# A change to a kernel

A Trainium2 kernel in raw Bass. Each change is traced through the code before it is run; then its result is given, and at the end why.

## The inputs

The reference program's inputs, by name, type and shape:

~~~text
L0_attn_a_x: float32 [1, 1024, 512]
L0_attn_a_wq: float32 [512, 512]
L0_attn_a_wk: float32 [512, 512]
L0_attn_a_wv: float32 [512, 512]
L0_attn_a_wo: float32 [512, 512]
L0_attn_b_Wq: float32 [4096, 512]
L0_attn_b_Wk: float32 [1024, 512]
L0_attn_b_Wv: float32 [1024, 512]
L0_attn_b_Wo: float32 [512, 4096]
L0_attn_b_q_norm_w: float32 [128]
L0_attn_b_k_norm_w: float32 [128]
L0_ffn_W_base: float32 [512, 512]
L0_ffn_b_base: float32 [512]
L0_ffn_W_router: float32 [8, 512]
L0_ffn_lora_A: float32 [8, 16, 512]
L0_ffn_lora_B: float32 [8, 512, 16]
~~~

## The kernel

This version passes the check below. Parts that the changes do not touch are left out, as marked.

~~~python
from contextlib import ExitStack
import numpy as np
import concourse.bass as bass
from concourse import mybir
F32 = mybir.dt.float32
F32R = mybir.dt.float32r
BF16 = mybir.dt.bfloat16
U32 = mybir.dt.uint32
ALU = mybir.AluOpType
ACT = mybir.ActivationFunctionType
AX = mybir.AxisListType
P = 128
T = 1024
C = 512
NT = T // P
KC = C // P
W = 512
LN_EPS = 1e-5
HA, DA = 32, 16
GA = 4
NGA = HA // GA
HB, KVB, DB = 32, 8, 128
GB = HB // KVB
RMS_EPS = 1e-6
NE, NR = 8, 16
ER = NE * NR
# ... lines 27 to 32 left out
def three_pass(pe, out, lhs, rhs, start, stop):
    (lh, ll), (rh, rl) = lhs, rhs
    pe.matmul(out, lh, rh, start=start, stop=False)
    pe.matmul(out, lh, rl, start=False, stop=False)
    return pe.matmul(out, ll, rh, start=False, stop=stop)
# ... lines 38 to 41 left out
                   "rows_out", "rows_turned", "recip_done", "heads_out", "v4_ready")
def take_stats(dve, stats, x, i):
# ... lines 44 to 55 stand in the diff
        for k, (src, _, _) in enumerate(self.pieces):
            sp.dma_start(self.raw[k][:, :], src).then_inc(self.raw_in[k if self.apart else 0], 16)
    def split_high(self, act, first=0, end=None):
        for k in list(range(len(self.pieces)))[first:end]:
            if self.apart:
                act.wait_ge(self.raw_in[k], 16)
            elif k == 0:
                act.wait_ge(self.raw_in[0], 16 * len(self.pieces))
            act.copy(self.pieces[k][1], self.raw[k][:, :]).then_inc(self.w_high, 1)
    def split_low(self, pool, first=0, end=None):
        for k in list(range(len(self.pieces)))[first:end]:
            _, high, low = self.pieces[k]
            pool.wait_ge(self.w_high, k + 1)
            pool.tensor_tensor(low, self.raw[k][:, :], high.bitcast(F32), ALU.subtract).then_inc(self.w_low, 1)
class LayerNorm:
    def __init__(self, nc, ctx, own, tag, x, xt_h, xt_l, const, ps, banks=(4, 5, 6), stats=None, xn=None):
        def sb(name, shape, dt=F32):
            return own.enter_context(nc.sbuf_tensor(f"{tag}_{name}", shape, dt))
        def sem(name):
            return ctx.enter_context(nc.semaphore(f"{tag}_{name}"))
        self.x, self.xt_h, self.xt_l, self.const = x, xt_h, xt_l, const
        self.stats_given = stats is not None
        self.bank = [ps[:, b, :] for b in banks]
# ... lines 79 to 82 left out
        self.xn = xn if xn is not None else sb("xn", [P, len(banks), C])
# ... lines 84 to 88 left out
        self.low_done = sem("low_done")
    def on_vector(self, dve, x_in=()):
        x, xn, mean_var, rstd = self.x, self.xn, self.mean_var, self.rstd
# ... lines 92 to 119 left out
    def turn(self, pe, i):
        pe.wait_ge(self.xn_ready, i + 1)
        nb = len(self.bank)
        if i >= nb:
            pe.wait_ge(self.low_done, i - nb + 1)
        for k in range(KC):
            last = pe.transpose(self.bank[i % nb][:, k * P:(k + 1) * P], self.xn[:, i % nb, k * P:(k + 1) * P],
                                self.const["ident"][:, :])
        last.then_inc(self.transposed, 1)
# ... lines 129 to 132 left out
class TileNorm:
    def __init__(self, nc, ctx, own, tag, x, xn, xt, bank, const):
        def sb(name, shape):
            return own.enter_context(nc.sbuf_tensor(f"{tag}_{name}", shape, F32))
        def sem(name):
            return ctx.enter_context(nc.semaphore(f"{tag}_{name}"))
        self.x, self.xn, self.xt, self.bank, self.const = x, xn, xt, bank, const
# ... lines 140 to 148 left out
        self.low_done = sem("low_done")
    def moments(self, dve, i):
        b = i % 2
        dve.bn_stats(self.stats[:, b, :], self.x[:, i, :]).then_inc(self.measured, 1)
        dve.wait_ge(self.measured, 3 * i + 1)
        dve.bn_aggr(self.mean_var[:, b, :], self.stats[:, b, :]).then_inc(self.measured, 1)
        dve.wait_ge(self.measured, 3 * i + 2)
        dve.tensor_scalar(self.var_eps[:, b:b + 1], self.mean_var[:, b, 1:2], LN_EPS, None, ALU.add).then_inc(self.measured, 1)
    def invert(self, pool, i):
        b = i % 2
        pool.wait_ge(self.measured, 3 * i + 3)
        pool.tensor_tensor(self.rstd[:, b:b + 1], self.var_eps[:, b:b + 1], self.const["neg_half"][:, 0:1],
                           ALU.pow).then_inc(self.inverted, 1)
    def centre(self, dve, i):
        b = i % 2
        dve.wait_ge(self.inverted, i + 1)
        if i:
# ... lines 166 to 175 stand in the diff
    def high(self, act, i):
        act.wait_ge(self.turned, i + 1)
        act.copy(self.xt(i)[0], self.bank.rearrange("p (k t) -> p k t", k=KC)).then_inc(self.high_done, 1)
    def low(self, dve, i):
        h, l = self.xt(i)
        dve.wait_ge(self.high_done, i + 1)
        dve.tensor_tensor(l, self.bank.rearrange("p (k t) -> p k t", k=KC), h.bitcast(F32),
                          ALU.subtract).then_inc(self.low_done, 1)
class TileFeedForward:
    N = C + ER + NE
    NA = ER + NE
    NH = 256
    def __init__(self, nc, ctx, own, tag, x, norm, weights, w, wb, banks, const):
        def sb(name, shape, dt=F32):
            return own.enter_context(nc.sbuf_tensor(f"{tag}_{name}", shape, dt))
        def sem(name):
            return ctx.enter_context(nc.semaphore(f"{tag}_{name}"))
        self.x, self.norm, self.weights, self.w, self.wb, self.const = x, norm, weights, w, wb, const
# ... lines 194 to 209 left out
        self.hid_out = sem("hid_out")
# ... lines 211 to 217 left out
        self.ht_low = sem("ht_low")
        self.summed = sem("summed")
        self.biased = sem("biased")
        self.added = sem("added")
    def load_bias(self, sp, bias_dram):
        sp.dma_start(self.bias[:, :], bias_dram.partition_broadcast(P)).then_inc(self.b_in, 16)
    def hidden(self, pe, i):
        N, NH = self.N, self.NH
# ... lines 226 to 241 left out
    def rank(self, dve, i):
        b = i % 2
        dve.wait_ge(self.hid_out, i + 1)
        if i >= 2:
            dve.wait_ge(self.gated, i - 1)
        dve.max(self.top[:, b, :], self.hid[:, b, ER:self.NA]).then_inc(self.ranked, 1)
        dve.wait_ge(self.ranked, 2 * i + 1)
        dve.max_index(self.top_i[:, b, :], self.top[:, b, :], self.hid[:, b, ER:self.NA]).then_inc(self.ranked, 1)
    def weigh(self, act, i):
        b = i % 2
        act.wait_ge(self.ranked, 2 * i + 1)
        act.activation(self.gap_e[:, b:b + 1], self.top[:, b, 0:1], ACT.Exp, bias=self.top[:, b, 1:2],
                       scale=-1.0).then_inc(self.exp_done, 1)
    def divide(self, dve, i):
        b = i % 2
        e, s = self.gap_e[:, b:b + 1], self.gap_s[:, b:b + 1]
        w0, w1 = self.w_top[:, b, 0:1], self.w_top[:, b, 1:2]
        dve.wait_ge(self.ranked, 2 * i + 2)
        dve.tensor_copy(self.top_f[:, b, :], self.top_i[:, b, 0:2]).then_inc(self.divided, 1)
        dve.wait_ge(self.exp_done, i + 1)
        dve.tensor_scalar(s, e, 1.0 / SCALING, 1.0 / SCALING, ALU.mult, ALU.add).then_inc(self.divided, 1)
        dve.wait_ge(self.divided, 4 * i + 2)
        dve.reciprocal(w0, s).then_inc(self.divided, 1)
        dve.wait_ge(self.divided, 4 * i + 3)
        dve.tensor_tensor(w1, e, w0, ALU.mult).then_inc(self.divided, 1)
    def route(self, pool, i):
        b = i % 2
        pool.wait_ge(self.divided, 4 * i + 4)
        if i >= 2:
            pool.wait_ge(self.hw_turned, i - 1)
        w = self.w_top[:, b, :]
        iota = self.const["iota"][:, :]
        pool.tensor_scalar(self.sel[:, b, :], iota, self.top_f[:, b, 0:1], w[:, 0:1], ALU.is_equal, ALU.mult).then_inc(self.step, 1)
        pool.tensor_scalar(self.w_e[:, b, :], iota, self.top_f[:, b, 1:2], w[:, 1:2], ALU.is_equal, ALU.mult).then_inc(self.step, 1)
        pool.wait_ge(self.step, 3 * i + 2)
        pool.tensor_tensor(self.w_e[:, b, :], self.w_e[:, b, :], self.sel[:, b, :], ALU.add).then_inc(self.step, 1)
        pool.wait_ge(self.step, 3 * i + 3)
        pool.tensor_tensor(self.hw[:, b, :].rearrange("p (e r) -> p e r", e=NE),
                           self.hid[:, b, 0:ER].rearrange("p (e r) -> p e r", e=NE),
                           self.w_e[:, b, :].unsqueeze(2).to_broadcast([P, NE, NR]), ALU.mult).then_inc(self.gated, 1)
    def main(self, pe, i):
        nb = len(self.main_banks)
        if i >= nb:
            pe.wait_ge(self.added, i - nb + 1)
        h, l = self.norm.xt(i)
# ... lines 287 to 296 stand in the diff
        if i:
            act.wait_ge(self.summed, i)
        act.copy(self.ht_h[:, :], self.hw_bank[:, 0:P]).then_inc(self.ht_high, 1)
    def low_weighted(self, dve, i):
        dve.wait_ge(self.ht_high, i + 1)
        dve.tensor_tensor(self.ht_l[:, :], self.hw_bank[:, 0:P], self.ht_h[:, :].bitcast(F32),
                          ALU.subtract).then_inc(self.ht_low, 1)
    def finish(self, pe, i):
        pe.wait_ge(self.ht_low, i + 1)
        if i == 0:
            pe.wait_ge(self.weights.w_low, KC + 1)
        three_pass(pe, self.main_banks[i % len(self.main_banks)], (self.ht_h[:, :], self.ht_l[:, :]), self.wb,
                   False, True).then_inc(self.summed, 1)
    def offset(self, pool, i):
        pool.wait_ge(self.norm.centred, i + 1)
        if i == 0:
            pool.wait_ge(self.b_in, 16)
        pool.tensor_tensor(self.x[:, i, :], self.x[:, i, :], self.bias[:, :], ALU.add).then_inc(self.biased, 1)
    def add(self, dve, i):
        dve.wait_ge(self.summed, i + 1)
        dve.wait_ge(self.biased, i + 1)
        dve.tensor_tensor(self.x[:, i, :], self.main_banks[i % len(self.main_banks)], self.x[:, i, :],
                          ALU.add).then_inc(self.added, 1)
        dve.wait_ge(self.added, i + 1)
# ... lines 321 to 328 left out
class FirstMaxima:
    BANKS = (0, 1, 2, 3, 4, 5)
    def __init__(self, nc, ctx, own, credited, const, ps, parts_dram):
        def sb(name, shape, dt=F32):
            return own.enter_context(nc.sbuf_tensor(f"ra_{name}", shape, dt))
        def sem(name):
            return ctx.enter_context(nc.semaphore(f"ra_{name}"))
        self.credited, self.const, self.ps, self.parts_dram = credited, const, ps, parts_dram
# ... lines 337 to 403 left out
    def split_max(self, dve, start=1, pieces_done=None):
        link = self.credited["link"]
        dve.wait_ge(self.credited["piece_max"], 1 + len(A_FIRST) if pieces_done is None else pieces_done)
# ... lines 407 to 416 left out
                          ALU.subtract).then_inc(link, 1)
    def take_max(self, dve):
# ... lines 419 to 425 stand in the diff
        def sb(name, shape, dt=F32):
            return own.enter_context(nc.sbuf_tensor(f"pa_{name}", shape, dt))
# ... lines 428 to 434 stand in the diff
        rot_done = sem("rot_done")
        high_done = sem("high_done")
        rest1_done = sem("rest1_done")
        mid_done = sem("mid_done")
        low_done = sem("low_done")
# ... lines 440 to 442 left out
        stored = [sem(f"stored{b}") for b in range(2)]
        block = own.enter_context(nc.Block())
        def take_part(eng, copy, done, i, a):
            n = 3 * i + a
# ... lines 447 to 453 stand in the diff
            start_at_one(sp, first.credited)
            for h in range(NT // 2):
                sp.wait_ge(staged_dve, 2 * (h + 1))
                sp.wait_ge(staged_act, 4 * (h + 1))
                for a in range(3):
# ... lines 459 to 465 stand in the diff
                sides = (0, 1) if h + 1 < NT // 2 else (0,)
                first.load_rows(sp, 0, h, sides)
                first.load_rows(sp, 1, h, sides)
            first.store_max(sp)
            sp.wait_ge(first.max_in[0], 16 * A_PARTS)
            sp.wait_ge(first.loaded[1], 16 * 2 * len(A_TERMS) * (NT // 2))
        @block.gpsimd
        def _(pool):
            norm.on_pool(pool)
            weights.split_low(pool)
            pool.wait_ge(weights.w_low, KC)
            first.make_ones(pool)
        @block.tensor
        def _(pe):
            def project(i):
# ... lines 481 to 484 left out
                pe.wait_ge(norm.low_done, 1 if i == 0 else NT)
# ... lines 486 to 496 left out
            def turn(i):
                pe.wait_ge(low_done, i + 1)
                for a in range(3):
                    n = 3 * i + a
                    if a == 2:
                        pe.wait_ge(staged_dve, i + 1)
                    elif i >= 1:
                        pe.wait_ge(staged_act, 2 * i - 1 + a)
                    for m in range(2 * KC):
                        last = pe.transpose(ps[:, 6 + n % 2, m * 64:(m + 1) * 64].bitcast(BF16),
                                            part[:, i % 2, a, m * P:(m + 1) * P], const["ident_bf"][:, :])
                    last.then_inc(transposed, 1)
# ... lines 509 to 552 left out
        def _(dve):
            norm.on_vector(dve, x_in)
            first.prepare(dve)
            for i in range(NT):
# ... lines 557 to 574 left out
                dve.tensor_tensor(part[:, i % 2, 2, :], rot[:, i % 2, :], part[:, i % 2, 1, :],
                                  ALU.subtract).then_inc(low_done, 1)
# ... lines 577 to 579 left out
            first.take_max(dve)
A_SETS = [("edge", 0, 0), ("rest", 0, 2), ("full", 1, 0), ("full", 1, 2), ("edge", 1, 4), ("rest", 1, 6)]
A_STEPS = [(k, h) for k, (kind, _, _) in enumerate(A_SETS) for h in (range(0, GA, 2) if kind == "rest" else range(GA))]
A_SET_END = [max(t for t, (k, _) in enumerate(A_STEPS) if k == n) for n in range(len(A_SETS))]
def blocks_a(k):
    kind, _, j = A_SETS[k]
# ... lines 586 to 592 stand in the diff
    S = len(A_STEPS)
# ... lines 594 to 603 left out
    with ExitStack() as own:
        def sb(name, shape, dt=F32):
            return own.enter_context(nc.sbuf_tensor(f"ra_{name}", shape, dt))
        q_st = first.q_st + [sb(f"q_st{b}", [P, GA, T], BF16) for b in range(2, A_BUFS)]
        k_st = first.k_st + [sb(f"k_st{b}", [P, GA, T], BF16) for b in range(2, A_BUFS)]
        v4 = [sb(f"v4{b}", [P, NT, GA, 32]) for b in range(2)]
        pt = [sb("pt0", [P, GA, 2 * W]), sb("pt1", [P, GA, 2 * W]), spare.rearrange("p (h n) -> p h n", h=GA)]
        mask, part_max, max_part, max_rows = first.mask, first.part_max, first.max_part, first.max_rows
# ... lines 612 to 618 stand in the diff
        loaded, max_in = first.loaded, first.max_in
# ... lines 620 to 650 left out
        def _(sp):
            def load(b, group):
                rows = [parts_dram[a].rearrange("(n g h d) t -> n g d h t", n=2, g=NGA, h=GA) for a in range(A_PARTS)]
                for s, (qa, ka) in enumerate(A_TERMS):
                    at = slice(s * DA, (s + 1) * DA)
                    for dst, n, a in ((q_st[b], 0, qa), (k_st[b], 1, ka)):
                        src = rows[a][n, group]
                        sp.dma_start(dst[at, :, :], src).then_inc(loaded[b], 16)
            def load_wo(k):
                sp.dma_start(wo_raw[:, k % 2, :], wo_dram[k * P:(k + 1) * P, :]).then_inc(wo_in[k], 16)
# ... lines 661 to 666 left out
            for g in range(NGA - 1):
                if g + 2 < NGA:
                    sp.wait_ge(scored, count(S, max(0, g - 1), 0))
                    load((g + 2) % A_BUFS, g + 2)
# ... lines 671 to 674 left out
                sp.wait_ge(max_in[b], 16 * A_PARTS * (NGA // A_BUFS))
# ... lines 676 to 681 stand in the diff
                pool.memset(v4[b][:, :, :, DA + 1:32], 0.0).then_inc(v4_zeroed, 1)
# ... lines 683 to 694 left out
            for k in range(KC):
                pool.wait_ge(wo_in[k], 16)
                pool.tensor_copy(wo_h[:, k, :], wo_raw[:, k % 2, :]).then_inc(wo_high, 1)
                pool.wait_ge(wo_high, k + 1)
                pool.tensor_tensor(wo_l[:, k, :], wo_raw[:, k % 2, :], wo_h[:, k, :].bitcast(F32),
                                   ALU.subtract).then_inc(wo_low, 1)
        @block.tensor
        def _(pe):
# ... lines 703 to 832 left out
def ffn_block(nc, ctx, tag, norm, weights, weights_made, x, xt_h, xt_l, w_h, w_l, wb_h, wb_l, const, ps, bias_dram, stats=None, out_dram=None):
    def sem(name):
        return ctx.enter_context(nc.semaphore(f"{tag}_{name}"))
    N = C + ER + NE
    NA = ER + NE
    NH = 256
    with ExitStack() as own:
        def sb(name, shape, dt=F32):
            return own.enter_context(nc.sbuf_tensor(f"{tag}_{name}", shape, dt))
# ... lines 842 to 857 left out
        hid_out = sem("hid_out")
# ... lines 859 to 863 left out
        ht_low = sem("ht_low")
        summed = sem("summed")
        biased = sem("biased")
        added = sem("added")
        stored = sem("stored")
# ... lines 869 to 1010 left out
def turned_in(t, s):
    u, j = (t - 1, s - 2) if s >= 2 else (t - 2, s + B_SLOTS - 2)
    return (u, j) if 0 <= u < B_STEPS and j <= u % NT else None
def mixed_in(t, s):
    u, j = (t - 1, s - 4) if s >= 4 else (t - 2, s + B_SLOTS - 4)
    return (u, j) if 0 <= u < B_STEPS and j <= u % NT else None
# ... lines 1017 to 1045 stand in the diff
        wqkv_dram, wo_dram = ins["wqkv"], ins["wbo"]
        wo_h, wo_l = wo[:, 0, :, :], wo[:, 1, :, :]
        xt_h = sb("xt_h", [P, KC, T], F32R)
# ... lines 1049 to 1055 stand in the diff
        kt_l = sb("kt_l", [P, PAD + 2 * T], F32R)
        v_h = sb("v_h", [P, VR, DB], F32R)
# ... lines 1058 to 1069 left out
        o_raw = sb("o_raw", [P, GB * P])
        o_h = sb("o_h", [P, GB * P], F32R)
        o_l = sb("o_l", [P, GB * P], F32R)
        raw_in = [sem(f"raw_in{k}") for k in range(KC)]
# ... lines 1074 to 1091 left out
        emptied = sem("emptied")
# ... lines 1093 to 1095 left out
        o_low = sem("o_low")
        out_done = sem("out_done")
# ... lines 1098 to 1116 stand in the diff
        o_projected = sem("o_projected")
        o_added = sem("o_added")
        block = own.enter_context(nc.Block())
        def turn_output(pe, i):
# ... lines 1121 to 1135 stand in the diff
            if i:
# ... lines 1137 to 1153 stand in the diff
        def score_columns(i, c):
            k0, k1 = key_spans(i)[c]
            return (P, 2 * P) if k1 - k0 == P else (0, k1 - k0)
        @block.sync
        def _(sp):
            def load(n, g, k, of_output):
                if n >= KC:
                    sp.wait_ge(split, n - KC + 1)
                if of_output:
# ... lines 1163 to 1170 stand in the diff
                for k in range(KC):
                    load(2 * KC * g + KC + k, g, k, True)
        @block.gpsimd
        def _(pool):
            def split_low(n, of_output):
                k = n % KC
                high, low = (wo_h, wo_l) if of_output else (w_h, w_l)
                src = raw[:, k, 0:C] if of_output else raw[:, k, :]
                pool.wait_ge(split_high, n + 1)
                pool.tensor_tensor(low[:, k, :], src, high[:, k, :].bitcast(F32), ALU.subtract).then_inc(split, 1)
            def step(t):
                for s in range(B_SLOTS):
                    if s == 4 and 0 <= t - 2 < B_STEPS:
# ... lines 1184 to 1186 left out
                        pool.tensor_copy(o_h[:, :], o_raw[:, :]).then_inc(o_high, 1)
                        pool.wait_ge(o_high, t - 1)
                        pool.tensor_tensor(o_l[:, :], o_raw[:, :], o_h[:, :].bitcast(F32), ALU.subtract).then_inc(o_low, 1)
# ... lines 1190 to 1194 left out
                    if i == 2 and s < KC and 0 <= g < KVB:
                        split_low(2 * KC * g + KC + s, True)
# ... lines 1197 to 1213 stand in the diff
                if m == 0:
                    f_weights.split_low(pool, 2, KC)
                if m == 1:
                    f_weights.split_low(pool, KC)
                if m >= LEAD - 2:
                    step(m - LEAD)
        @block.tensor
        def _(pe):
            def project(t, k):
                i = t % NT
                cols = slice(i * P, (i + 1) * P)
                if k == 0 and t >= 1:
# ... lines 1226 to 1234 stand in the diff
                           (w_h[:, k, 0:NQ], w_l[:, k, 0:NQ]), k == 0, k == KC - 1)
# ... lines 1236 to 1243 stand in the diff
                for h in range(GB):
                    pe.transpose(ring_bank("q", t)[:, h * P:(h + 1) * P], nat[:, h, :], const["ident"][:, :])
                ring_free("k", t)
                pe.transpose(ring_bank("k", t)[:, 0:P], nat[:, GB, :], const["ident"][:, :]).then_inc(qk_turned, 1)
# ... lines 1248 to 1258 stand in the diff
                three_pass(pe, ps[:, n % 2, 0:k1 - k0], (qt_h[:, t % 2, h, :], qt_l[:, t % 2, h, :]),
                           (kt_h[:, at + k0:at + k1], kt_l[:, at + k0:at + k1]), True, True).then_inc(scored, 1)
            def turn(u, j):
                if j == 0:
                    pe.wait_ge(normed, GB * (u + 1))
                ring_free("p", u, j)
                for h in range(GB):
                    last = pe.transpose(ring_bank("p", u, j)[:, h * P:(h + 1) * P], prob[:, u % 2, h, j * P:(j + 1) * P],
                                        const["ident"][:, :])
                last.then_inc(turned, 1)
            def mix(u, j):
                i, n = u % NT, blocks_before(u) + j
                if j == 0:
# ... lines 1272 to 1279 stand in the diff
            def project_out(u):
                pe.wait_ge(o_low, u + 1)
# ... lines 1282 to 1288 left out
            def step(t):
                for s in range(B_SLOTS):
# ... lines 1291 to 1294 left out
                    if turned_in(t, s):
                        turn(*turned_in(t, s))
                    if s < KC and 0 <= t + 2 < B_STEPS:
                        project(t + 2, s)
                    if mixed_in(t, s):
                        mix(*mixed_in(t, s))
# ... lines 1301 to 1321 stand in the diff
            for m in range(-1, LEAD + B_STEPS + 2):
                middle(m)
                if m >= LEAD - 2:
                    step(m - LEAD)
        @block.scalar
        def _(act):
            def split_high_of(n, of_output):
                k = n % KC
                high = wo_h if of_output else w_h
                src = raw[:, k, 0:C] if of_output else raw[:, k, :]
                act.wait_ge(raw_in[k], 16 * (n // KC + 1))
                act.copy(high[:, k, :], src).then_inc(split_high, 1)
# ... lines 1334 to 1339 left out
            def squares_of(t):
# ... lines 1341 to 1345 left out
                for h in range(GB + 1):
                    src = ps[:, 2, h * P:(h + 1) * P] if h < GB else ps[:, 3, 0:DB]
# ... lines 1348 to 1362 left out
            def step(t):
                for s in range(B_SLOTS):
# ... lines 1365 to 1368 left out
                    if taken_in(t, s) is not None:
# ... lines 1370 to 1373 left out
                        act.copy(o_raw[:, :], ps[:, 7, :]).then_inc(o_out, 1)
# ... lines 1375 to 1390 left out
                        split_high_of(2 * KC * (g + 1) + s - 2, False)
            def middle(m):
# ... lines 1393 to 1405 stand in the diff
                    split_high_of(m - 2, False)
            for m in range(-1, LEAD + B_STEPS + 2):
                middle(m)
                if m in (-1, 0):
                    f_weights.split_high(act, 2 * m + 2, 2 * m + 4)
# ... lines 1411 to 1415 left out
        def _(dve):
# ... lines 1417 to 1463 left out
            for part in (kt_h, kt_l):
                last = dve.tensor_scalar(part[:, 0:PAD], const["rel"][:, 0:PAD], 0.0, None, ALU.mult)
# ... lines 1466 to 1473 stand in the diff
                    if 0 <= t < B_STEPS and score_piece(t % NT, s):
# ... lines 1475 to 1483 left out
                    if s == 5 and 0 <= t + 2 < B_STEPS:
                        dve.wait_ge(squared, t + 3)
                        dve.scalar_tensor_tensor(ms_eps[:, t % 2, :], sq_sum[:, t % 2, :], DB * RMS_EPS,
                                                 slope_sq[:, (t + 2) // NT, :], ALU.add, ALU.mult).then_inc(ms_ready, 1)
                    if s == 6 and 0 <= t + 2 < B_STEPS:
                        scale_qk(t + 2)
                    if s == 7 and 0 <= t - 2 < B_STEPS:
# ... lines 1491 to 1523 stand in the diff
                    step(m - LEAD)
def hybrid_layer_kernel(nc, ins, out_dram):
    with ExitStack() as ctx:
        def sb(name, shape, dt=F32):
            return ctx.enter_context(nc.sbuf_tensor(name, shape, dt))
        x = sb("x", [P, NT, C])
        const = {
            "ident": sb("ident", [P, P]),
            "ident_bf": sb("ident_bf", [P, P], BF16),
            "rel": sb("rel", [P, T]),
            "trig": sb("trig", [P, NT, 4]),
            "slopes": sb("slopes", [P, HB]),
# ... lines 1536 to 1539 left out
        ps = ctx.enter_context(nc.psum_tensor("ps", [P, 8, W], F32))
        parts_dram = [nc.dram_tensor(f"parts{a}", [2 * C, T], BF16, kind="Internal").ap() for a in range(3)]
        x_in = [ctx.enter_context(nc.semaphore(f"x_in{share}")) for share in range(4)]
        loaded = ctx.enter_context(nc.semaphore("const_loaded"))
        made = ctx.enter_context(nc.semaphore("const_made"))
        def allocate(own, tag, w_drams):
            def room(name, shape):
                return [own.enter_context(nc.sbuf_tensor(f"{tag}_{name}_{part}", shape, F32R)) for part in "hl"]
            xt = room("xt", [P, KC, T])
            parts, pieces = [], []
            for m, dram in enumerate(w_drams):
                rows, n = dram.shape
                high, low = room(f"w{m}", [P, rows // P, n])
# ... lines 1553 to 1555 left out
        a_credited = {n: ctx.enter_context(nc.semaphore(f"ra_{n}")) for n in ROTARY_CREDITED}
        def ffn(own, tag):
            xt, parts, pieces = allocate(own, tag, [ins["wf"], ins["wb"]])
            weights = Weights(nc, ctx, own, tag, pieces)
            norm = LayerNorm(nc, ctx, own, f"{tag}n", x, *xt, const, ps)
            return lambda out: ffn_block(nc, ctx, tag, norm, weights, False, x, *xt, *parts, const, ps, ins["bf"], None, out)
        with ExitStack() as rotary:
            prob = rotary.enter_context(nc.sbuf_tensor("prob", [P, 2, GB, T], F32))
# ... lines 1564 to 1569 stand in the diff
                v_all = held.enter_context(nc.sbuf_tensor("v_all", [P, NT, C], F32))
                first = FirstMaxima(nc, ctx, held, a_credited, const, ps, parts_dram)
                w_norm2 = first.rows[:, 3, 0:4 * DB].bitcast(F32).rearrange("p (n d) -> p n d", n=2)
                with ExitStack() as own:
                    xt_l = own.enter_context(nc.sbuf_tensor("a_xt_l", [P, KC, T], F32R))
                    w_h, w_l = [own.enter_context(nc.sbuf_tensor(f"a_w_{part}", [P, KC, 3 * C], F32R)) for part in "hl"]
                    pieces = [(ins["wa"][k * P:(k + 1) * P, :], w_h[:, k, :], w_l[:, k, :]) for k in range(KC)]
                    weights = Weights(nc, ctx, own, "a", pieces, apart=True, raw=first.raw_weights())
                    norm = LayerNorm(nc, ctx, own, "an", x, xt_h, xt_l, const, ps, banks=(6, 7),
                                     xn=spare[:, 3 * 2 * C:3 * 2 * C + 2 * C].rearrange("p (b n) -> p b n", b=2))
                    with nc.Block() as block:
                        @block.sync
                        def _(sp):
                            for name in ("ident", "rel", "trig", "slopes", "iota"):
                                sp.dma_start(const[name][:], ins[name]).then_inc(loaded, 16)
                            sp.dma_start(w_norm2[:, :, :], ins["w_norm"].partition_broadcast(P)).then_inc(loaded, 16)
                            for i in range(NT):
                                sp.dma_start(x[:, i, :], ins["x"][i * P:(i + 1) * P, :]).then_inc(x_in[i * len(x_in) // NT], 16)
# ... lines 1588 to 1590 left out
                        def _(dve):
                            dve.memset(const["neg_half"][:, :], -0.5)
                            dve.wait_ge(loaded, 16 * 6)
                            dve.tensor_copy(const["ident_bf"][:, :], const["ident"][:, :])
# ... lines 1595 to 1604 stand in the diff
    p = np.arange(P, dtype=np.float32)[:, None]
# ... lines 1606 to 1643 left out
    ins = {n: nc.dram_tensor(f"in_{n}", a.shape, mybir.dt.from_np(a.dtype), kind="ExternalInput").ap()
           for n, a in arrays.items()}
# ... lines 1646 to 1649 left out
~~~

## The check

Each version is built for the chip and then run in the instruction-level simulator with its race detector on. The run must end, and the outputs must be finite and agree with the reference within bounds. A version can fail by a data race, a semaphore race, a deadlock, NaN or inf, wrong values, a read of memory that it has not written, or a refusal by the build. The simulator fills memory that was never written with NaN and refuses most reads of bytes that still belong to an earlier tile.

## Change 1, to the kernel above

~~~diff
--- before.py
+++ after.py
@@ -44,12 +44,12 @@
     tile, done = stats
     dve.bn_stats(tile[:, i, :], x[:, i, :]).then_inc(done, 1)
 class Weights:
-    def __init__(self, nc, ctx, own, tag, pieces, apart=False, raw=None):
+    def __init__(self, nc, ctx, own, tag, pieces, apart=False, raw=None, raw_in=None):
         self.pieces = pieces
         self.apart = apart
         self.raw = raw or [own.enter_context(nc.sbuf_tensor(f"{tag}_raw{k}", [P, src.shape[-1]], F32))
                            for k, (src, _, _) in enumerate(pieces)]
-        self.raw_in = [ctx.enter_context(nc.semaphore(f"{tag}_raw_in{k}")) for k in range(len(pieces) if apart else 1)]
+        self.raw_in = raw_in or [ctx.enter_context(nc.semaphore(f"{tag}_raw_in{k}")) for k in range(len(pieces) if apart else 1)]
         self.w_high = ctx.enter_context(nc.semaphore(f"{tag}_w_high"))
         self.w_low = ctx.enter_context(nc.semaphore(f"{tag}_w_low"))
     def load(self, sp):
@@ -166,10 +166,10 @@
             dve.wait_ge(self.turned, i)
         dve.tensor_scalar(self.xn[:, :], self.x[:, i, :], self.mean_var[:, b, 0:1], self.rstd[:, b:b + 1],
                           ALU.subtract, ALU.mult).then_inc(self.centred, 1)
-    def turn(self, pe, i):
+    def turn(self, pe, i, bank_free=None):
         pe.wait_ge(self.centred, i + 1)
-        if i:
-            pe.wait_ge(self.low_done, i)
+        if bank_free:
+            pe.wait_ge(*bank_free)
         for k in range(KC):
             last = pe.transpose(self.bank[:, k * P:(k + 1) * P], self.xn[:, k * P:(k + 1) * P], self.const["ident"][:, :])
         last.then_inc(self.turned, 1)
@@ -287,10 +287,9 @@
         for k in range(KC):
             wh, wl = self.w(k)
             three_pass(pe, self.main_banks[i % nb], (h[:, k, :], l[:, k, :]), (wh[:, 0:C], wl[:, 0:C]), k == 0, False)
-    def turn_weighted(self, pe, i):
+    def turn_weighted(self, pe, i, bank_free):
         pe.wait_ge(self.gated, i + 1)
-        if i:
-            pe.wait_ge(self.ht_low, i)
+        pe.wait_ge(*bank_free)
         pe.transpose(self.hw_bank[:, 0:P], self.hw[:, i % 2, :], self.const["ident"][:, :]).then_inc(self.hw_turned, 1)
     def high_weighted(self, act, i):
         act.wait_ge(self.hw_turned, i + 1)
@@ -419,7 +418,7 @@
         dve.wait_ge(self.credited["max_turned"], 1 + 1)
         dve.tensor_copy(self.max_rows[0:A_PARTS * A_UNITS, :],
                         self.ps[0:A_PARTS * A_UNITS, 4, 0:P // 2].bitcast(BF16)).then_inc(self.credited["max_out"], 1)
-def rotary_projection_block(nc, ctx, norm, weights, xt_h, xt_l, w_h, w_l, v_all, o_all, spare, first, const, ps, parts_dram, x_in):
+def rotary_projection_block(nc, ctx, norm, weights, xt_h, xt_l, w_h, w_l, v_all, o_all, spare, stage_room, first, const, ps, parts_dram, x_in):
     def sem(name):
         return ctx.enter_context(nc.semaphore(f"pa_{name}"))
     with ExitStack() as own:
@@ -428,7 +427,8 @@
         prod = o_all[:, 0:NT // 2, :].rearrange("p (b r) (a c) -> p b (r a) c", b=2, a=2)
         rot = o_all[:, NT // 2:NT, :].rearrange("p (b r) c -> p b (r c)", b=2)
         part = spare[:, 0:3 * 2 * C].bitcast(BF16).rearrange("p (b a n) -> p b a n", b=2, a=3)
-        stage = sb("stage", [P, 2, 3, 2 * KC, 2 * P], BF16)
+        stage = [half.rearrange("p (a m t) -> p a m t", a=3, t=2 * P)
+                 for half in (sb("stage", [P, 3 * 2 * KC * 2 * P], BF16)[:, :], stage_room.bitcast(BF16))]
         projected = sem("projected")
         prod_done = sem("prod_done")
         v_done = sem("v_done")
@@ -447,7 +447,7 @@
             eng.wait_ge(transposed, n + 1)
             if i % 2 == 0 and i >= 4:
                 eng.wait_ge(stored[i // 2 % 2], 16 * 6 * (i // 4))
-            copy(stage[:, i // 2 % 2, a, :, (i % 2) * P:(i % 2 + 1) * P],
+            copy(stage[i // 2 % 2][:, a, :, (i % 2) * P:(i % 2 + 1) * P],
                  ps[:, 6 + n % 2, :].bitcast(BF16).rearrange("p (m t) -> p m t", t=P)).then_inc(done, 1)
         @block.sync
         def _(sp):
@@ -459,7 +459,7 @@
                     for n in range(2):
                         rows = parts_dram[a].rearrange("(n m p) t -> n p m t", n=2, p=P)
                         sp.dma_start(rows[n, :, 0:KC, 2 * h * P:2 * (h + 1) * P],
-                                     stage[:, h % 2, a, n * KC:(n + 1) * KC, :]).then_inc(stored[h % 2], 16)
+                                     stage[h % 2][:, a, n * KC:(n + 1) * KC, :]).then_inc(stored[h % 2], 16)
                 sp.wait_ge(stored[h % 2], 16 * 6 * (h // 2 + 1))
                 if h == 0:
                     sp.wait_ge(weights.w_low, KC)
@@ -586,7 +586,7 @@
     return {"edge": [(j, 0, 0), (j + 1, P, W + P), (j + 3, 3 * P, W)],
             "rest": [(j, 2 * P, 0)],
             "full": [(j, 0, 0), (j + 1, 0, W)]}[kind]
-def rotary_attention_block(nc, ctx, v_all, o_all, spare, wo_h, wo_l, first, const, ps, parts_dram, wo_dram):
+def rotary_attention_block(nc, ctx, v_all, o_all, spare, wo_h, wo_l, first, const, ps, parts_dram, wo_dram, raw_room, later_loads):
     credited = first.credited
     def sem(name):
         return credited[name] if name in credited else ctx.enter_context(nc.semaphore(f"ra_{name}"))
@@ -612,7 +612,7 @@
         o_rows = sb("o_rows", [P, 2, W])
         recip = sb("recip", [P, 4, GA])
         gate_pool = sb("gate_pool", [P, 2])
-        wo_raw = sb("wo_raw", [P, 2, C])
+        wo_raw = raw_room.rearrange("p (b n) -> p b n", b=2)
         wo_in = [sem(f"wo_in{k}") for k in range(KC)]
         wo_high = sem("wo_high")
         wo_low = sem("wo_low")
@@ -676,6 +676,9 @@
             for k in range(2, KC):
                 sp.wait_ge(wo_low, k - 1)
                 load_wo(k)
+            sp.wait_ge(wo_low, KC)
+            for dst, src, done in later_loads:
+                sp.dma_start(dst[:, :], src).then_inc(done, 16)
         @block.gpsimd
         def _(pool):
             for b in range(2):
@@ -1017,29 +1020,34 @@
 def taken_in(t, s):
     before = mixed_in(t, s - 1) if s else mixed_in(t - 1, B_SLOTS - 1)
     return before[0] if before and before[1] == before[0] % NT else None
-def ring_jobs():
-    place = {}
+def shared_jobs(banks, first_keys):
+    place, last = {}, {}
+    def add(t, *job):
+        n = len(place)
+        bank = banks[n % len(banks)] if t > 1 else first_keys if job[0] == "k" else banks[0]
+        place[job] = n, bank, last.get(bank)
+        last[bank] = n
     for t in range(-2, B_STEPS + 2):
         for s in range(B_SLOTS):
             if s == 2 and 0 <= t + 1 < B_STEPS:
-                place["q", t + 1] = len(place)
-                place["k", t + 1] = len(place)
+                add(t, "q", t + 1)
+                add(t, "k", t + 1)
             if turned_in(t, s):
-                place["p", *turned_in(t, s)] = len(place)
+                add(t, "p", *turned_in(t, s))
             if s == 7 and 0 <= t - 2 < B_STEPS:
-                place["o", t - 2] = len(place)
+                add(t, "o", t - 2)
     return place
-def stream_block(nc, ctx, x, prob, o_all, wo, const, ps, ins):
+def stream_block(nc, ctx, x, prob, o_all, wo, f_room, f_raw, f_raw_in, const, ps, ins):
     def sem(name):
         return ctx.enter_context(nc.semaphore(f"ab_{name}"))
     NQ = GB * DB
     NW = NQ + 2 * DB
-    RING = 3
-    LEAD = NT + 2
+    LEAD = NT
+    SCORES, PROJECTED, SHARED, MIXED = (0, 1), (2, 3), (4, 5, 6), 7
     VR = 12
     PT = 3
     PAD = P
-    job_of = ring_jobs()
+    job_of = shared_jobs(SHARED, MIXED)
     with ExitStack() as own:
         def sb(name, shape, dt=F32):
             return own.enter_context(nc.sbuf_tensor(f"ab_{name}", shape, dt))
@@ -1049,7 +1057,7 @@
         xt_l = sb("xt_l", [P, KC, T], F32R)
         w_h = sb("w_h", [P, KC, NW], F32R)
         w_l = sb("w_l", [P, KC, NW], F32R)
-        raw = sb("raw", [P, KC, NW])
+        raw = f_room[:, 0:KC * NW].rearrange("p (k n) -> p k n", k=KC)
         qt_h = sb("qt_h", [P, 2, GB, P], F32R)
         qt_l = sb("qt_l", [P, 2, GB, P], F32R)
         kt_h = sb("kt_h", [P, PAD + 2 * T], F32R)
@@ -1098,19 +1106,18 @@
         def tile_of(i):
             cols = slice(i * P, (i + 1) * P)
             return xt_h[:, :, cols], xt_l[:, :, cols]
+        turn_bank = ps[:, SHARED[2], :]
         F_N = TileFeedForward.N
         f_rooms = [(a[:, :, :].rearrange("p r n -> p (r n)")[:, at:at + F_N], b[:, :, :].rearrange("p r n -> p (r n)")[:, at:at + F_N])
                    for a, b, at in ((pt_h, pt_l, 0), (pt_h, pt_l, F_N), (v_h, v_l, 4 * DB))]
         f_rooms.append((kt_h[:, PAD + T:PAD + T + F_N], kt_l[:, PAD + T:PAD + T + F_N]))
         fb_room = (o_h[:, :], o_l[:, :])
-        f_raw = prob[:, 0, :, :].rearrange("p h n -> p (h n)")
-        f_raw = [f_raw[:, k * F_N:(k + 1) * F_N] for k in range(KC)] + [f_raw[:, KC * F_N:KC * F_N + C]]
         f_pieces = [(ins["wf"][k * P:(k + 1) * P, :], *f_rooms[k]) for k in range(KC)] + [(ins["wb"], *fb_room)]
-        f_weights = Weights(nc, ctx, own, "f1", f_pieces, apart=True, raw=f_raw)
-        f_norm = TileNorm(nc, ctx, own, "f1n", x, o_raw, tile_of, ps[:, 5, :], const)
+        f_weights = Weights(nc, ctx, own, "f1", f_pieces, apart=True, raw=f_raw, raw_in=f_raw_in)
+        f_norm = TileNorm(nc, ctx, own, "f1n", x, o_raw, tile_of, turn_bank, const)
         ff = TileFeedForward(nc, ctx, own, "f1", x, f_norm, f_weights, lambda k: f_rooms[k], fb_room,
-                             (ps[:, 3, :], (ps[:, 0, :], ps[:, 1, :]), ps[:, 6, :]), const)
-        b_norm = TileNorm(nc, ctx, own, "bn", x, sb("xn", [P, C]), tile_of, ps[:, 7, :], const)
+                             (ps[:, MIXED, :], (ps[:, SHARED[1], :],), turn_bank), const)
+        b_norm = TileNorm(nc, ctx, own, "bn", x, sb("xn", [P, C]), tile_of, turn_bank, const)
         ot_turned = sem("ot_turned")
         ot_high = sem("ot_high")
         ot_low = sem("ot_low")
@@ -1121,15 +1128,15 @@
             if i:
                 pe.wait_ge(ot_low, i)
             for k in range(KC):
-                last = pe.transpose(ps[:, 4, k * P:(k + 1) * P], o_all[:, i, k * P:(k + 1) * P], const["ident"][:, :])
+                last = pe.transpose(ps[:, SCORES[1], k * P:(k + 1) * P], o_all[:, i, k * P:(k + 1) * P], const["ident"][:, :])
             last.then_inc(ot_turned, 1)
         def high_output(act, i):
             act.wait_ge(ot_turned, i + 1)
-            act.copy(tile_of(i)[0], ps[:, 4, :].rearrange("p (k t) -> p k t", k=KC)).then_inc(ot_high, 1)
+            act.copy(tile_of(i)[0], ps[:, SCORES[1], :].rearrange("p (k t) -> p k t", k=KC)).then_inc(ot_high, 1)
         def low_output(dve, i):
             h, l = tile_of(i)
             dve.wait_ge(ot_high, i + 1)
-            dve.tensor_tensor(l, ps[:, 4, :].rearrange("p (k t) -> p k t", k=KC), h.bitcast(F32),
+            dve.tensor_tensor(l, ps[:, SCORES[1], :].rearrange("p (k t) -> p k t", k=KC), h.bitcast(F32),
                               ALU.subtract).then_inc(ot_low, 1)
         def project_output(pe, i):
             pe.wait_ge(ot_low, i + 1)
@@ -1137,17 +1144,17 @@
                 pe.wait_ge(o_added, i)
             h, l = tile_of(i)
             for k in range(KC):
-                last = three_pass(pe, ps[:, 2, :], (h[:, k, :], l[:, k, :]), (wo_h[:, k, :], wo_l[:, k, :]),
+                last = three_pass(pe, ps[:, SCORES[0], :], (h[:, k, :], l[:, k, :]), (wo_h[:, k, :], wo_l[:, k, :]),
                                   k == 0, k == KC - 1)
             last.then_inc(o_projected, 1)
         def add_output(dve, i):
             dve.wait_ge(o_projected, i + 1)
-            dve.tensor_tensor(x[:, i, :], ps[:, 2, :], x[:, i, :], ALU.add).then_inc(o_added, 1)
+            dve.tensor_tensor(x[:, i, :], ps[:, SCORES[0], :], x[:, i, :], ALU.add).then_inc(o_added, 1)
             dve.wait_ge(o_added, i + 1)
         def tiles(m, *lags):
             return [m - lag if 0 <= m - lag < NT else None for lag in lags]
         def ring_bank(*job):
-            return ps[:, 4 + job_of[job] % RING, :]
+            return ps[:, job_of[job][1], :]
         def key_columns(t):
             at = PAD + t // NT % 2 * T + t % NT * P
             return slice(at, at + P)
@@ -1163,8 +1170,8 @@
                     sp.dma_start(raw[:, k, 0:C], wo_dram[g, k * P:(k + 1) * P, :]).then_inc(raw_in[k], 16)
                 else:
                     sp.dma_start(raw[:, k, :], wqkv_dram[g, k * P:(k + 1) * P, :]).then_inc(raw_in[k], 16)
-            f_weights.load(sp)
             ff.load_bias(sp, ins["bf"])
+            sp.wait_ge(f_weights.w_low, KC + 1)
             for g in range(KVB):
                 for k in range(KC):
                     load(2 * KC * g + k, g, k, False)
@@ -1197,17 +1204,16 @@
                     if i == 5 and 3 <= s < 3 + KC and g + 1 < KVB and t >= 0:
                         split_low(2 * KC * (g + 1) + s - 3, False)
             def middle(m):
-                i, j, v = tiles(m, 2, 3, 0)
-                if i is not None:
-                    ff.route(pool, i)
-                if j is not None:
-                    b_norm.invert(pool, j)
-                if i is not None:
-                    ff.offset(pool, i)
+                v, b, c = tiles(m, 0, 2, 3)
+                if 3 <= m < 3 + KC:
+                    split_low(m - 3, False)
+                if c is not None:
+                    b_norm.invert(pool, c)
+                if b is not None:
+                    ff.route(pool, b)
+                    ff.offset(pool, b)
                 if v is not None:
                     f_norm.invert(pool, v)
-                if 2 <= m < 2 + KC:
-                    split_low(m - 2, False)
             f_weights.split_low(pool, 0, 2)
             for m in range(LEAD + B_STEPS + 2):
                 middle(m)
@@ -1226,9 +1232,6 @@
                     pe.wait_ge(scaled, t)
                 if k == 0 and t < NT:
                     pe.wait_ge(b_norm.low_done, t + 1)
-                if k == 0 and t == 0:
-                    pe.wait_ge(o_added, NT)
-                    pe.wait_ge(ff.hid_out, NT)
                 if i == 0:
                     pe.wait_ge(split, 2 * KC * (t // NT) + k + 1)
                 three_pass(pe, ps[:, 2, :], (xt_h[:, k, cols], xt_l[:, k, cols]),
@@ -1236,8 +1239,15 @@
                 three_pass(pe, ps[:, 3, 0:2 * DB], (xt_h[:, k, cols], xt_l[:, k, cols]),
                            (w_h[:, k, NQ:NW], w_l[:, k, NQ:NW]), k == 0, k == KC - 1).then_inc(projected, 1)
             def ring_free(*job):
-                if job_of[job] >= RING:
-                    pe.wait_ge(emptied, job_of[job] - RING + 1)
+                _, bank, before = job_of[job]
+                if before is not None:
+                    pe.wait_ge(emptied, before + 1)
+                elif bank == MIXED:
+                    pe.wait_ge(ff.hid_out, NT - 1)
+                elif bank == SHARED[1]:
+                    pe.wait_ge(ff.added, NT)
+                elif bank == SHARED[2]:
+                    pe.wait_ge(b_norm.low_done, NT)
             def turn_qk(t):
                 pe.wait_ge(scaled, t + 1)
                 ring_free("q", t)
@@ -1248,11 +1258,12 @@
             def score(t, h, c, n):
                 i = t % NT
                 if h == 0 and c == 0:
-                    pe.wait_ge(emptied, job_of["k", t] + 1)
+                    pe.wait_ge(emptied, job_of["k", t][0] + 1)
                 if n >= 2:
                     pe.wait_ge(shifted, n - 1)
                 elif n == 0:
-                    pe.wait_ge(ff.added, NT)
+                    pe.wait_ge(o_added, NT)
+                    pe.wait_ge(ot_low, NT)
                 k0, k1 = key_spans(i)[c]
                 at = key_columns(t - i).start
                 k0 = min(k0, k1 - 2 * P)
@@ -1272,8 +1283,8 @@
                     if u:
                         pe.wait_ge(o_out, u)
                     else:
-                        pe.wait_ge(b_norm.low_done, NT)
-                pe.wait_ge(emptied, job_of["p", u, j] + 1)
+                        pe.wait_ge(emptied, job_of["k", 2][0] + 1)
+                pe.wait_ge(emptied, job_of["p", u, j][0] + 1)
                 at = (u - i + j) % VR
                 three_pass(pe, ps[:, 7, :], (v_h[:, at, :], v_l[:, at, :]),
                            (pt_h[:, n % PT, :], pt_l[:, n % PT, :]), j == 0, j == i).then_inc(mixed, 1)
@@ -1301,21 +1312,23 @@
                     if s == 7 and 0 <= t - 2 < B_STEPS:
                         project_out(t - 2)
             def middle(m):
-                o, v, a, b = tiles(m, -1, 0, 1, 2)
-                c, = tiles(m, 3)
+                o, v, a, b, c = tiles(m, -1, 0, 1, 2, 3)
                 if o is not None:
                     turn_output(pe, o)
                 if v is not None:
                     project_output(pe, v)
                 if a is not None:
-                    f_norm.turn(pe, a)
+                    f_norm.turn(pe, a, (b_norm.low_done, a - 2) if a >= 3 else (ff.ht_low, a - 1) if a >= 2 else
+                                (f_norm.low_done, a) if a else None)
                 if b is not None:
                     ff.main(pe, b)
-                    ff.turn_weighted(pe, b)
+                    ff.turn_weighted(pe, b, (f_norm.low_done, min(b + 2, NT)))
                 if a is not None:
+                    if a == NT - 1:
+                        pe.wait_ge(emptied, job_of["k", 0][0] + 1)
                     ff.hidden(pe, a)
                 if c is not None:
-                    b_norm.turn(pe, c)
+                    b_norm.turn(pe, c, (ff.ht_low, min(c + 2, NT)))
                 if b is not None:
                     ff.finish(pe, b)
             pe.wait_ge(made, 3)
@@ -1393,13 +1406,14 @@
                 o, a, b, c = tiles(m, -1, 1, 2, 3)
                 if o is not None:
                     high_output(act, o)
+                if b is not None:
+                    ff.weigh(act, b)
                 if a is not None:
                     f_norm.high(act, a)
                 if b is not None:
                     ff.high_weighted(act, b)
                 if a is not None:
                     ff.take_hidden(act, a)
-                    ff.weigh(act, a)
                 if c is not None:
                     b_norm.high(act, c)
                 if 2 <= m < 2 + KC:
@@ -1466,8 +1480,6 @@
             last.then_inc(made, 1)
             def step(t):
                 for s in range(B_SLOTS):
-                    if t == 0 and s == 0:
-                        dve.wait_ge(f_weights.w_low, KC + 1)
                     if t == 1 and s == 0:
                         dve.wait_ge(ot_turned, NT)
                         dve.wait_ge(ff.summed, NT)
@@ -1491,33 +1503,32 @@
                         u = t - 2
                         dve.wait_ge(out_done, u + 1)
                         if u >= NT:
-                            dve.wait_ge(emptied, job_of["o", u - NT] + 1)
+                            dve.wait_ge(emptied, job_of["o", u - NT][0] + 1)
                         dve.tensor_tensor(x[:, u % NT, :], ring_bank("o", u), x[:, u % NT, :], ALU.add).then_inc(emptied, 1)
             def middle(m):
-                o, v, a, b = tiles(m, -1, 0, 1, 2)
-                c, = tiles(m, 3)
+                o, v, a, b, c, d = tiles(m, -1, 0, 1, 2, 3, 4)
                 if c is not None:
                     ff.add(dve, c)
                     b_norm.moments(dve, c)
+                if d is not None:
+                    b_norm.low(dve, d)
+                if b is not None:
+                    ff.rank(dve, b)
                 if o is not None:
                     low_output(dve, o)
+                if b is not None:
+                    ff.divide(dve, b)
                 if c is not None:
                     b_norm.centre(dve, c)
                 if v is not None:
                     add_output(dve, v)
-                    f_norm.moments(dve, v)
                 if a is not None:
                     f_norm.low(dve, a)
                 if v is not None:
+                    f_norm.moments(dve, v)
                     f_norm.centre(dve, v)
                 if b is not None:
                     ff.low_weighted(dve, b)
-                if a is not None:
-                    ff.rank(dve, a)
-                if c is not None:
-                    b_norm.low(dve, c)
-                if a is not None:
-                    ff.divide(dve, a)
             for m in range(-1, LEAD + B_STEPS + 2):
                 middle(m)
                 if m >= LEAD - 2:
@@ -1564,6 +1575,11 @@
             wo = rotary.enter_context(nc.sbuf_tensor("wo", [P, 2, GB, C], F32R))
             o_all = prob[:, 1, :, :].rearrange("p h (a n) -> p (h a) n", n=C)
             spare = prob[:, 0, :, :].rearrange("p h n -> p (h n)")
+            FN = TileFeedForward.N
+            f_room = rotary.enter_context(nc.sbuf_tensor("f1_raw", [P, KC * FN + C], F32))
+            f_raw = [f_room[:, k * FN:(k + 1) * FN] for k in range(KC)] + [f_room[:, KC * FN:]]
+            f_raw_in = [ctx.enter_context(nc.semaphore(f"f1_raw_in{k}")) for k in range(KC + 1)]
+            f_loads = [(f_raw[k], ins["wf"][k * P:(k + 1) * P, :] if k < KC else ins["wb"], f_raw_in[k]) for k in range(KC + 1)]
             xt_h = wo[:, :, :, :].rearrange("p a h n -> p (a h n)").rearrange("p (k t) -> p k t", k=KC)
             wo_h, wo_l = wo[:, 0, :, :], wo[:, 1, :, :]
             with ExitStack() as held:
@@ -1595,10 +1611,11 @@
                             dve.scalar_tensor_tensor(const["w_norm"][:, :], w_norm2[:, 0, :], DB ** -0.5, w_norm2[:, 1, :],
                                                      ALU.mult, ALU.mult).then_inc(made, 1)
                             dve.wait_ge(made, 1)
-                    rotary_projection_block(nc, ctx, norm, weights, xt_h, xt_l, w_h, w_l, v_all, o_all, spare, first, const,
-                                            ps, parts_dram, x_in)
-                rotary_attention_block(nc, ctx, v_all, o_all, spare, wo_h, wo_l, first, const, ps, parts_dram, ins["wao"])
-            stream_block(nc, ctx, x, prob, o_all, wo, const, ps, ins)
+                    rotary_projection_block(nc, ctx, norm, weights, xt_h, xt_l, w_h, w_l, v_all, o_all, spare,
+                                            f_room[:, 0:3 * KC * 2 * P], first, const, ps, parts_dram, x_in)
+                rotary_attention_block(nc, ctx, v_all, o_all, spare, wo_h, wo_l, first, const, ps, parts_dram, ins["wao"],
+                                       f_room[:, 0:2 * C], f_loads)
+            stream_block(nc, ctx, x, prob, o_all, wo, f_room, f_raw, f_raw_in, const, ps, ins)
         with ExitStack() as own:
             ffn(own, "f2")(out_dram)
 def tables():
~~~

### Trace

1. Hunks in order.
 - `Weights` takes `raw_in`.
 - `TileNorm.turn` and `turn_weighted` take a `bank_free` pair in place of their own `low_done` / `ht_low` waits.
 - `stage` becomes two halves, one of them in `f_room`. `wo_raw` moves into `f_room[:, 0:2 * C]`.
 - The FFN weights are loaded at the end of the attention block, and `raw` of the stream lies in `f_room`.
 - `shared_jobs` replaces `ring_jobs`. `LEAD` goes from 10 to 8. PSUM is divided into scores 0,1; projections 2,3; shared 4,5,6; bank 7 mixed.
 - `turn_bank` (6) serves `f_norm`, `hw_bank` and `b_norm`; main uses bank 5; hidden uses bank 7.
 - `ring_free`, `score`, `mix`, `project` and every `middle` change waits or order.
 - DVE loses the `w_low` wait at t=0.

2. Room. `f_room` has 4·648+512 = 3104 words. `stage_room` takes 3·4·256 = 3072 words, or 6144 bf16 = 3·8·256, which fits the rearrange. `raw` takes 4·768 = 3072 and `wo_raw` 1024. Projection and stream each grow by 12416−12288 = 128 bytes. Attention grows by 8320 bytes, and its total cannot be formed.

3. Succession in `f_room`. sp waits `stored[h % 2]` for each h, so stage reads are over before its `load_wo`. `sp.wait_ge(wo_low, KC)` follows the last pool read of `wo_raw` before the later loads. In the stream `sp.wait_ge(f_weights.w_low, KC + 1)` precedes the raw loads, and each `w_low` follows its `w_high`. Each weight DMA has its own `f1_raw_in{k}`, awaited at 16. The removed DVE wait protected `prob[:, 0]`, which no longer holds `f_raw`. Closed.

4. `turn_bank` order on PE at m: `f_norm.turn(m-1)`, `turn_weighted(m-2)`, `b_norm.turn(m-3)`.
 - a=1 waits `f_norm.low_done` 1. a=2 waits `ht_low` 1. a=3 waits `b_norm.low_done` 1. Each is the preceding use.
 - Tail: is `turn_weighted(7)` at m=9 ordered after `b_norm.low(5)`? Its pair gives only `f_norm.low_done` 8. But `gated` 8 needs `divide(7)`, issued on DVE at m=9 after `b_norm.low(5)`. The Trainium skill says the VectorE queue is strict FIFO. Closed.
 - `b_norm.turn(7)` at m=10 needs `centred` 8, and `centre(7)` follows `low(6)` on DVE. Closed.

5. Middle loop for cycles, typical m. DVE `add(c)` needs finish of m−1. `rank(b)` needs `take_hidden` of m−1. `divide(b)` needs `weigh(b)`, now early on ACT. `f_norm.low(a)` needs PE's turn, which needs `b_norm.low(m-4)`, issued earlier in the same DVE pass. `low_weighted(b)` needs `turn_weighted(b)`, which needs `f_norm.low(a)`, earlier on DVE. `b_norm.turn(c)` needs `low_weighted(b)`, after which DVE waits for nothing more in that pass. No cycle.

6. Job numbers, by hand. t=-1: q0 n0 bank 4, k0 n1 bank 7. t=0: q1 n2 bank 4, k1 n3 bank 7. t=1: q2 n4 bank 4, k2 n5 bank 7, p(0,0) n6 bank 4. t=2: q3 n7 bank 5, k3 n8 bank 6. Steps t=-2,-1,0,1,2 run at m=6,7,8,9,10.

7. Bank 7 among hidden and keys. At m=7 `hidden(6)` writes, then step(-1) turns k0 after `pe.wait_ge(ff.hid_out, NT - 1)`, which is 7: tile 6 taken. At m=8 `hidden(7)` waits `emptied` ≥ 2, so k0 is out. Then, still at m=8, step(0) reaches `turn_qk(1)` at s=2.
 What orders k1 after `take_hidden(7)` on ACT? In `ring_free("k", 1)` `before` is 1, so the first branch runs: `pe.wait_ge(emptied, before + 1)`, again `emptied` ≥ 2, already met before `hidden(7)`. The `hid_out` branch is not taken, and its count would be 7 anyway.

8. Other waits on PE between `hidden(7)` and k1.
 - `b_norm.turn(5)` waits `centred` 6 and `ht_low` 7. `low_weighted(6)` depends on ACT's `high_weighted(6)`, issued before `take_hidden(7)`. `finish(6)` is the same.
 - `project(2, k)` waits `scaled` 2 and `b_norm.low_done` 3, both from earlier passes.
 - `score` waits `emptied` 2, `o_added`, `ot_low`. The score handling is in DVE's step; DVE's middle(8) depends on ACT `weigh(6)`, `high(7)`, `high_weighted(6)`, all before `take_hidden(7)`.
 - `turn_qk(1)` waits `scaled` 2, from DVE step(-1).
 No printed wait reaches `hid_out` 8. The k1 transpose writes columns 0:128 of bank 7, where `hidden(7)`'s result lies. The body of `take_hidden` is left out, but `hid_out` is the code's own release for that bank. The Trainium skill says a TensorE write and a ScalarE read of one bank and quadrant must be semaphore-guarded. This is an unordered write after read.

9. Bank 6 at t=2. k3 has no earlier ring job there, so PE waits `b_norm.low_done` ≥ 8 in step(2), m=10. DVE issues `b_norm.low(d)` with d = m−4, so tile 7 comes in middle(11), after DVE's step(2). In that step `dve.wait_ge(squared, t + 3)` at s=5 asks for 5, which needs `project(4, 3)`, issued by PE at s=3, after the blocked `turn_qk(3)`. PE waits on DVE and DVE, through ACT, on PE. This is a hang as well, two passes later than step 8.

10. Remaining places. Bank 5: `main(i)` with one bank waits `added` ≥ i, and q3 waits `ff.added` 8, from middle(10). Scores: bank 0 is released by `o_added` 8, bank 1 by `ot_low` 8. `mix(0,0)` waits k2's `emptied`. `pt`, `v` and `o_h` rooms are overwritten after PE work that follows `finish(7)`, or after `summed` 8. Closed.

11. Weighing. Two faults stand: the unordered bank 7 reuse at m=8, and the cycle over bank 6 at m=10. The first is missing from the order whatever the timing and is reached earlier, so the race detector should report it before the stop. If it overlooks that pair, the run should hang instead. Forecast: a data race in bank 7 between `take_hidden(7)` and the k1 transpose.

Verdict before the run: it fails with a data race (chance of passing: 4 in 100).

### Result

The version failed with a data race.

~~~text
PsumBankConflict: PSUM bank conflict (core 0): PE WRITE(ps) and the earlier Activation READ(ps) both use PSUM bank 7, partitions 0-31, and nothing orders them: the earlier instruction is Activation instruction #338 and engine PE is only synchronized with Activation instructions through #337.
Prior Instruction I-14076 : ACT TensorCopy wait:S[f1_gated]>=6 out=[dt.float32@f1_hid_set+136:[[272, 128], [1, 136]]] in=[dt.float32@ps_set+3704:[[4096, 128], [1, 136]]]  update:S[f1_hid_out]++1
Current Instruction I-6627 :  PE Matmult wait:S[ab_emptied]>=2 out=[dt.float32@ps_set+3584:[[4096, 128], [1, 128]]] in=[dt.float32@ident_set:[[128, 128], [1, 128]], dt.float32@ab_nat_set+512:[[640, 128], [1, 128]]] start_tensor_calc=True stop_tensor_calc=True is_transpose=True tile_size=(128, 128) tile_position=(0, 0)  update:S[ab_qk_turned]++1
~~~

## Trying a fix

Steps 7 and 8 found it: I-6627 is the k1 transpose into bank 7 under `ab_emptied` >= 2, and I-14076 is `take_hidden(7)`, which needs `hid_out` 8. Step 9's bank 6 cycle follows, so `b_norm.low(7)` must move into DVE's `middle(10)`.

~~~diff
--- before.py
+++ after.py
@@ -1243,4 +1243,6 @@
                 if before is not None:
                     pe.wait_ge(emptied, before + 1)
+                    if job == ("k", 1):
+                        pe.wait_ge(ff.hid_out, NT)
                 elif bank == MIXED:
                     pe.wait_ge(ff.hid_out, NT - 1)
@@ -1511,5 +1513,5 @@
                     ff.add(dve, c)
                     b_norm.moments(dve, c)
-                if d is not None:
+                if d is not None and d < NT - 1:
                     b_norm.low(dve, d)
                 if b is not None:
@@ -1530,4 +1532,6 @@
                 if b is not None:
                     ff.low_weighted(dve, b)
+                if c == NT - 1:
+                    b_norm.low(dve, c)
             for m in range(-1, LEAD + B_STEPS + 2):
                 middle(m)
~~~

`hid_out` 8 comes from ACT's `middle(8)` after `hidden(7)`, so k1 is ordered without a cycle. At m=10 `b_norm.low(7)` needs only the turn and the high copy of that pass, and k3 can then pass. The main risk is p(0,0): it now waits for q2's `emptied` at the same slot, and DVE's slot for q2 is left out. No space is added; passing is likely. Chance of passing: 77 in 100.

The patched version passed the check.

The pass confirms the patched lines together; no run tested a hunk alone, and it was not run on a chip. The patch cures the bank 7 fault with one wait: k1, and the PE work queued behind it, now come after that read. "which needs `hid_out` 8" is false: the read raises it to 8. "must move" is too strong: `shared_jobs` might instead keep every job of t=2 off bank 6, which means o(0), job 11, as well as k3. The p(0,0) risk was a guess at left-out lines.

## Why change 1 failed

The rule, in the Trainium skill's PSUM page and in the message, is that PE and ACT in one bank and quadrant must be ordered. The original kernel kept hidden in bank 3, apart from the ring, behind `pe.wait_ge(ff.hid_out, NT)` in `project`.

For bank 6 the rule is that an engine must not wait for a signal that its partner issues only after work still queued behind that wait.

On a chip an overlap raises `PSUM_COLLISION`, and an early transpose destroys unread columns; how often is not run.

The trace in hindsight. The trace's forecast was right. Steps 7 and 8 decided it.

The result settles the doubt in step 8 over the left-out `take_hidden`: it does read bank 7, from column 120.

Step 9's hang was not run: the race stopped the first run, and the try mended both at once. It leans on left-out lines for `squared` and for the place of `turn_qk`. By the printed code it is likely real. The patched version removes it by giving `low_done` 8 at the end of DVE's `middle(10)`, before step(2). Step 10's room claims also lean on left-out lines.

To carry over. When PSUM banks are reassigned so that a ring shares one with another user, check each later job in that bank against the last read by the other user, since a wait for the previous ring job covers only that job and what its release is ordered after. A first-use branch is not enough where the two users alternate. Check too that the release which a first use waits for is issued before the releasing engine needs work queued behind that wait.
